# A change to a kernel

A Trainium2 kernel in raw Bass. Each change is traced through the code before it is run; then its result is given, and at the end why.

## The inputs

From the reference program:

~~~python
kernel_name = 'mk_prb_d1_jaxref_r4_87b623'
~~~

The reference program's inputs, by name, type and shape:

~~~text
L0_attn_x: float32 [16, 512, 256]
L0_attn_Wq: float32 [256, 256]
L0_attn_bq: float32 [256]
L0_attn_Wk: float32 [256, 256]
L0_attn_bk: float32 [256]
L0_attn_Wv: float32 [256, 256]
L0_attn_bv: float32 [256]
L0_attn_Wo: float32 [256, 256]
L0_attn_bo: float32 [256]
L0_ffn_gate_w: float32 [8, 256]
L0_ffn_beta: float32 [8]
L0_ffn_gate_proj_w: float32 [8, 256, 512]
L0_ffn_up_proj_w: float32 [8, 256, 512]
L0_ffn_down_proj_w: float32 [8, 512, 256]
L0_ffn_shared_gate_w: float32 [1, 256, 512]
L0_ffn_shared_up_w: float32 [1, 256, 512]
L0_ffn_shared_down_w: float32 [1, 512, 256]
~~~

## The kernel

This version passes the check below. Parts that the changes do not touch are left out, as marked.

~~~python
from contextlib import ExitStack
import concourse.bass as bass
from concourse import mybir
F32 = mybir.dt.float32
F32R = mybir.dt.float32r
BF16 = mybir.dt.bfloat16
F16 = mybir.dt.float16
U32 = mybir.dt.uint32
I32 = mybir.dt.int32
ALU = mybir.AluOpType
ACT = mybir.ActivationFunctionType
AX = mybir.AxisListType
# ... lines 13 to 19 left out
def moe_attention_layer(nc, x, wq_t, wk_t, wv_t, wo_t, bq, bk, bv, bo, gate_t, beta,
                        gate_w, up_w, down_w, sh_gate, sh_up, sh_down, out):
    B, S, D = x.shape
    E = gate_w.shape[0]
    M = gate_w.shape[2]
    KD = D // P
    MC = M // P
    T = S // P
    NT = B * T
    H = 16
    DH = D // H
    SCALE = 1.0 / float(DH) ** 0.5
    HG = 4
    G = H // HG
# ... lines 34 to 43 left out
    of = out.rearrange("b s d -> (b s) d")
# ... lines 45 to 50 left out
    with ctx:
# ... lines 52 to 57 left out
        split_arena = sb("split_arena", [P, SPLIT_WORDS], F32R)
# ... lines 59 to 73 left out
        before = sb("before", [P, P], BF16)
# ... lines 75 to 94 left out
        def hold(eng, semaphore, value):
            eng.wait_ge(semaphore, value)
            eng.sem_inc(s_passed, 1)
        def after(eng, semaphore, value):
            if not (isinstance(value, int) and value <= 0):
                eng.wait_ge(semaphore, value)
        def hold_after(eng, semaphore, value):
            if not (isinstance(value, int) and value <= 0):
                hold(eng, semaphore, value)
        def is_first(b):
            return isinstance(b, int) and b == 0
        def projected(eng):
            eng.drain().then_inc(s_proj, 1)
            eng.wait_ge(s_proj, 4)
# ... lines 109 to 252 left out
        def at(t, r, q, k):
            b = t + k
            if isinstance(b, int) and not 0 <= b < B:
# ... lines 256 to 259 left out
        def store_qk(sp, b, v, which=(0, 1)):
# ... lines 261 to 353 left out
        def p_tensor(pe):
# ... lines 355 to 378 left out
            def prefix(b):
                pe.wait_ge(p_mb, b + 1)
                pe.wait_ge(p_xlo, min(b + 3, B) if isinstance(b, int) else b + 3)
# ... lines 382 to 412 left out
            def turn(t, r, q):
# ... lines 414 to 433 left out
                if b is not None:
                    if isinstance(b, int) and b == 0:
# ... lines 436 to 450 left out
        def p_scalar(act):
# ... lines 452 to 455 left out
            def normalise(b, u, n):
                v = u % 2
                g, k = GROUP_OF[b]
                act.wait_ge(p_ln, LN * g + LN)
                after(act, p_xst[v], 16 * pairs(u, n))
                after(act, p_tr, b - 1)
                for a in range(T):
                    last = act.activation(p_xn[:, v, a, :], p_x[:, u, a, :], ACT.Identity,
                                          bias=shifted[:, g % 2, k * T + a:k * T + a + 1],
                                          scale=rstd[:, g % 2, k * T + a:k * T + a + 1])
                last.then_inc(p_xnr, 1)
                act.wait_ge(p_xnr, b + 1)
                act.dma_start(xn_d[ds(b * S, S), :].rearrange("(a p) d -> p a d", p=P),
                              p_xn[:, v, :, :]).then_inc(p_xst[v], 16)
# ... lines 470 to 500 left out
            def turn(t, r, q):
# ... lines 502 to 505 left out
                if old[0] is not None:
                    if isinstance(t, int) and t == 2:
# ... lines 508 to 520 left out
                if later[0] is not None:
                    normalise(*later)
                if isinstance(t, int) and t == -2:
# ... lines 524 to 530 left out
        def p_vector(dve):
# ... lines 532 to 545 left out
            def variance(g):
# ... lines 547 to 551 left out
                dve.tensor_tensor(part[:, 1, 0:w], m0, m1, ALU.subtract)
# ... lines 553 to 575 left out
            def choose(b, u):
                logits = p_v[:, u % 2, :, D:L]
                then, k = chain(p_rt, RT, b)
                if isinstance(b, int) and b == 0:
# ... lines 580 to 599 left out
            def allot(b):
# ... lines 601 to 611 left out
                then(dve.tensor_tensor(start[:, :], upto, need[:, :], ALU.subtract))
                then(dve.scalar_tensor_tensor(out=offset[:, :], in0=start[:, :], scalar=float(BLK), in1=behind[:, :],
                                              op0=ALU.mult, op1=ALU.subtract))
# ... lines 615 to 628 left out
            def rows_lo(b, u):
                for c in range(KD):
                    dve.wait_ge(p_xhi, 2 * b + c + 1)
                    last = dve.tensor_tensor(p_xt[:, u, 1, c, :], psum[:, c, :],
                                             p_xt[:, u, 0, c, :].bitcast(F32), ALU.subtract)
                last.then_inc(p_xlo, 1)
            def proj_lo(b, u, k):
                for m in range(KD):
                    dve.wait_ge(p_hi, 4 * b + 2 * k + m + 1)
                    dve.scalar_tensor_tensor(out=p_qk[:, u % 2, k, 1, m, :], in0=psum[:, 2 + 2 * k + m, :],
                                             scalar=bqk[:, k, m:m + 1],
                                             in1=p_qk[:, u % 2, k, 0, m, :].bitcast(F32),
                                             op0=ALU.add, op1=ALU.subtract).then_inc(p_lo, 1)
# ... lines 642 to 656 left out
            def split_weights():
                for n in range(2):
                    dve.wait_ge(s_whi, n + 1)
                    dve.tensor_tensor(wqk[:, 1, n, :, :].rearrange("p k n -> p (k n)"), wqk_raw[:, n, :],
                                      wqk[:, 0, n, :, :].rearrange("p k n -> p (k n)").bitcast(F32),
                                      ALU.subtract).then_inc(s_wlo, 1)
                dve.wait_ge(s_whi, 3)
                dve.tensor_tensor(wvg[:, 1, :, :], wvg_raw[:, :, :], wvg[:, 0, :, :].bitcast(F32),
                                  ALU.subtract).then_inc(s_wlo, 1)
# ... lines 666 to 703 left out
            def run_places():
# ... lines 705 to 718 left out
                dve.tensor_tensor(bare_at[:, 1:2], unit_id[:, 1:2], solo_at[:, 1:2], ALU.subtract)
# ... lines 720 to 756 left out
            def turn(t, r, q):
# ... lines 758 to 768 left out
                if isinstance(t, int) and t == -2:
# ... lines 770 to 773 left out
                if isinstance(t, int) and t == B:
# ... lines 775 to 787 left out
                if done[0] is not None and not (isinstance(t, int) and t == B):
# ... lines 789 to 854 left out
        def is_last(i):
            return isinstance(i, int) and i == ROUNDS
# ... lines 857 to 860 left out
        def run(i, k):
            if k == len(RUNS):
                i, k = i + 1, 0
            if is_last(i):
# ... lines 865 to 871 left out
        def over_runs(eng, body):
            with eng.Fori(0, ROUNDS - 1) as i:
# ... lines 874 to 881 left out
        b_h = split_take(2, MC, S)
        split_take(2 * 3 * 1024)
        b_cx = split_take(2, KD, S)
# ... lines 885 to 891 left out
        b_hf = plain_take(2, S)
# ... lines 893 to 896 left out
        b_uc = plain_take(2, S)
        b_zb = plain_take(2, S)
# ... lines 899 to 917 left out
        def c_sync(sp):
# ... lines 919 to 946 left out
            def body(i, k):
                if is_last(i):
# ... lines 949 to 959 left out
                if isinstance(i, int) and k == 2:
                    zero_bare()
                if isinstance(i, int) and k == 3:
                    load_shared()
            over_runs(sp, body)
        def c_gpsimd(pool):
# ... lines 966 to 975 left out
            def down_lo(i, k):
# ... lines 977 to 979 left out
                pool.tensor_tensor(c_w[:, v, 1, 2, :], c_raw[:, 2, :], c_w[:, v, 0, 2, :].bitcast(F32),
                                   ALU.subtract).then_inc(c_dlo, 1)
# ... lines 982 to 996 left out
            def body(i, k):
                if is_last(i):
# ... lines 999 to 1002 left out
                if not (isinstance(n, int) and n == NRUN - 2):
# ... lines 1004 to 1009 left out
        def c_tensor(pe):
# ... lines 1011 to 1019 left out
            def body(i, k):
# ... lines 1021 to 1033 left out
                if not is_last(i):
# ... lines 1035 to 1044 left out
        def c_scalar(act):
# ... lines 1046 to 1068 left out
            def body(i, k):
# ... lines 1070 to 1072 left out
                more = not is_last(i)
# ... lines 1074 to 1092 left out
                if isinstance(i, int) and i == ROUNDS - 1 and k == 2:
# ... lines 1094 to 1101 left out
        def c_vector(dve):
            def w_lo(v, piece, n):
                dve.wait_ge(c_whi, 3 * n + piece + 1)
                dve.tensor_tensor(c_w[:, v, 1, piece, :], c_raw[:, piece, :], c_w[:, v, 0, piece, :].bitcast(F32),
                                  ALU.subtract).then_inc(c_wlo, 1)
            def x_lo(v, n, wide):
                cols = S if wide else S // 2
                for c in range(KD):
                    dve.wait_ge(c_xhi, 2 * n + c + 1)
                    last = dve.tensor_tensor(c_xt[:, v, 1, c, 0:cols], psum[:, 4 + c, 0:cols],
                                             c_xt[:, v, 0, c, 0:cols].bitcast(F32), ALU.subtract)
                last.then_inc(c_xlo, 1)
            def shared_lo(j):
                dve.wait_ge(b_whi, j + 1)
                dve.scalar_tensor_tensor(out=b_w[:, 1, j, :], in0=b_raw[:, j, :], scalar=(0.5 if j == 2 else 1.0),
                                         in1=b_w[:, 0, j, :].bitcast(F32),
                                         op0=ALU.mult, op1=ALU.subtract).then_inc(b_wlo, 1)
# ... lines 1119 to 1124 left out
            dve.tensor_tensor(wo[:, 1, :, :], wo_raw[:, :, :], wo[:, 0, :, :].bitcast(F32), ALU.subtract)
# ... lines 1126 to 1131 left out
            def body(i, k):
# ... lines 1133 to 1135 left out
                more = not is_last(i)
                def hid_lo(m):
                    dve.wait_ge(c_hhi, 4 * n + m + 1)
                    dve.tensor_tensor(c_h[:, u, 1, m, 0:cols], c_hf[:, m % 2, 0:cols],
                                      c_h[:, u, 0, m, 0:cols].bitcast(F32), ALU.subtract).then_inc(c_hlo, 1)
# ... lines 1141 to 1174 left out
        b_hhi = sem("b_hidden_hi")
        b_hlo = sem("b_hidden_lo")
# ... lines 1177 to 1186 left out
        b_zl = [sem(f"b_denominators_moved{s}") for s in range(2)]
        b_ul = [sem(f"b_sums_moved{s}") for s in range(2)]
        b_rc = sem("b_reciprocal")
        b_rs = sem("b_reciprocal_stored")
        b_zbl = [sem(f"b_reciprocal_spread{c}") for c in range(2)]
        b_uz = sem("b_normalised")
        b_cs = sem("b_context_summed")
        b_chi = sem("b_context_hi")
        b_clo = sem("b_context_lo")
        b_yy = sem("b_rows_projected")
        b_stg = sem("b_staged")
        b_vts = sem("b_value_total_staged")
        b_ga = [sem(f"b_gathered{half}") for half in range(2)]
        b_sc = sem("b_routed_scaled")
        b_f = sem("b_routed_added")
        b_fin = sem("b_result_half_ready")
        b_st = sem("b_result_stored")
        LAG_TM, LAG_M, LAG_T, LAG_SEL, LAG_V, LAG_U = 5, 6, 8, 10, 14, 15
        LAG_RC, LAG_RS, LAG_SP, LAG_N, LAG_CH, LAG_CL = 17, 18, 19, 21, 22, 23
        def turns(eng, turn):
            turn(0)
            turn(1)
            with eng.Fori(2, B - 1) as t:
                turn(t)
            for t in range(B - 1, B + 2):
                turn(t)
        def valid(b):
            return not isinstance(b, int) or 0 <= b < B
        def due(t, h, lag):
            b = t + (h - lag) // H
            return (b, (h - lag) % H) if valid(b) else (None, None)
        def due_group(t, h, lag):
            b, r = due(t, h, lag)
            return (b, r // 4) if r is not None and r % 4 == 0 else (None, None)
        def due_chunk(t, h, lag):
            b, g = due_group(t, h, lag)
            return (b, g // 2) if g is not None and g % 2 == 1 else (None, None)
        def step_due(t, h, first):
            b, m = t - 1 + (h - first) // H, (h - first) % H
            return (b, m // 2) if m < 2 * MC and m % 2 == 0 and valid(b) else (None, None)
        def chunk_due(t, h):
            if h == 1 and valid(t - 2):
                return t - 2, 3
            if h in (11, 13, 15) and valid(t - 1):
                return t - 1, (h - 11) // 2
            return None, None
        def b_sync(sp):
            def load_v(b, g):
                s = g % 2
                hold_after(sp, b_vc, 4 * b + g - 1)
                sp.dma_start(b_vd[:, s, :, :], v_d[ds(b, 1), :, :, g * 64:(g + 1) * 64].rearrange(
                    "o p a c -> p (o a) c")).then_inc(b_ldv[s], 16)
            def store_reciprocal(b, c):
                hold(sp, b_rc, 2 * b + c + 1)
                sp.dma_start(rz_d[c, :, :].rearrange("h (k s) -> (h k) s", s=64), b_rz[0:64, c, :]).then_inc(b_rs, 16)
            def spread_reciprocal(b, c):
                hold(sp, b_rs, 16 * (2 * b + c) + 16)
                sp.dma_start(b_zb[:, c, :], rz_d[c, :, :].unsqueeze(1).to_broadcast([2 * HG, DH, S])
                             ).then_inc(b_zbl[c], 16)
            def turn(t):
                for h in range(H):
                    b, c = due_chunk(t, h, LAG_RS)
                    if b is not None:
                        store_reciprocal(b, c)
                    b, c = due_chunk(t, h, LAG_SP)
                    if b is not None:
                        spread_reciprocal(b, c)
                    if h in (3, 7) and valid(t):
                        load_qk(sp, t, (h + 5) // 4)
                    if h in (11, 15) and valid(t + 1):
                        load_qk(sp, t + 1, h // 15)
                    b, g = due_group(t, h, 7)
                    if b is not None:
                        load_v(b, g)
                    if h == 8 and valid(t):
                        hold_after(sp, b_tr, 2 * t)
                        sp.dma_start(b_x[:, :, :], xn_d[ds(t * S, S), :].rearrange("(a p) d -> p a d", p=P)
                                     ).then_inc(b_ldx, 16)
                    if h == 10 and valid(t - 1):
                        hold_after(sp, b_st, 16 * (t - 1))
# ... lines 1267 to 1272 stand in the diff
                v = b_pt[:, g % 2, 2 * p:2 * p + 2, :, :].rearrange("p r k s -> p (r k) s")
                pool.affine_select(out=v[:, 0:16:2, :], in_=v[:, 0:16:2, :], compare_op=ALU.is_ge, fill=0.0,
                                   base=0, pattern=[[0, 8], [1, P]], channel_multiplier=-1)
# ... lines 1276 to 1294 stand in the diff
                    hold(pool, b_f, 6 * b - 2 + 2 * half)
                if k == 0:
                    hold(pool, b_stg, b + 1)
                pool.indirect_dma_start(b_y[:, n, a, :], None, y_d,
                                        bass.IndirectOffsetOnAxis(b_ix[:, a, n:n + 1], 0)
                                        ).then_inc(b_ga[half], 16)
            def add_bias(b, half):
                v = b_o[:, 2 * half:2 * half + 2, :]
                pool.wait_ge(b_ldo, 16 * b + 16)
                pool.tensor_tensor(v, v, bo_sb[:, :].unsqueeze(1).to_broadcast([P, 2, D]), ALU.add).then_inc(b_f, 1)
            def add_routed(b, half, n):
                v = b_o[:, 2 * half:2 * half + 2, :]
                pool.wait_ge(b_sc, 8 * b + 4 * half + 4)
                pool.wait_ge(b_f, 6 * b + (half + 1 if n == 0 else 2 * half + 3))
                pool.tensor_tensor(v, v, b_y[:, n, 2 * half:2 * half + 2, :], ALU.add).then_inc(b_f, 1)
            def turn(t):
                for h in range(H):
                    b, r = due(t, h, LAG_SEL)
# ... lines 1313 to 1326 stand in the diff
                        gather(t - 1, h - 4)
                    if h in (13, 15) and valid(t - 1):
                        add_bias(t - 1, (h - 13) // 2)
                    if h == 15 and valid(t - 1):
                        for n in range(2):
                            add_routed(t - 1, 0, n)
            pool.wait_ge(c_dlo, NRUN)
            pool.wait_ge(b_wlo, 3)
            pool.memset(b_pt[:, :, :, 7, :].rearrange("p s r k -> p (s r) k"), 0.0).then_inc(b_zeroed, 1)
            pool.memset(b_v[:, :, :, :, 1].rearrange("p s a c -> p (s a c)"), 1.0).then_inc(b_zeroed, 1)
            pool.wait_ge(b_zeroed, 2)
            turns(pool, turn)
        def b_tensor(pe):
            def scores(b, r):
                g, p, half = r // 4, r % 4 // 2, r % 2
                if r % 4 == 0:
                    pe.wait_ge(b_ldqk[g], 128 * b + 128)
                for par in range(2):
                    rows = slice(64 * par, 64 * par + 48)
                    after(pe, b_mx, 32 * b + 2 * r + par - 1)
                    for i in (2 * half, 2 * half + 1):
                        cols = P if i == 0 else 2 * P
                        last = pe.matmul(psum[:, par, (i % 2) * 2 * P:(i % 2) * 2 * P + cols],
                                         b_q[rows, g, p, i * P:(i + 1) * P],
                                         b_k[rows, g, p, (i + 1) * P - cols:(i + 1) * P],
                                         start=True, stop=True)
                    last.then_inc(b_s, 1)
            def turn_maxima(b, g):
                pe.wait_ge(b_mx, 32 * b + 8 * g + 8)
                after(pe, b_nlo, 4 * b + g)
                if g == 0:
                    after(pe, b_xlo, 2 * b - 1)
                pe.transpose(psum[:, 5, 0:P], b_nm[:, g % 2, :], ident[:, :]).then_inc(b_nt, 1)
            def scores_t(b, r):
                g, p, half = r // 4, r % 4 // 2, r % 2
                if r % 4 == 0:
                    pe.wait_ge(b_ldm[g % 2], 16 * (2 * b + g // 2) + 16)
                    pe.wait_ge(b_ldl[g % 2], 16 * (2 * b + g // 2) + 16)
                after(pe, b_ex, 32 * b + 2 * r)
                for j in (2 * half, 2 * half + 1):
                    for par in range(2):
                        rows = slice(64 * par, 64 * par + 50)
                        cols = P if j == T - 1 else 2 * P
                        last = pe.matmul(psum[:, 2 + par, (j % 2) * 2 * P:(j % 2) * 2 * P + cols],
                                         b_k[rows, g, p, j * P:(j + 1) * P],
                                         b_q[rows, g, p, j * P:j * P + cols],
                                         start=True, stop=True)
                        if j % 2 == 1:
                            last.then_inc(b_t, 1)
            def values(b, g):
                s = g % 2
                if is_first(b) and g == 0:
                    pe.wait_ge(b_zeroed, 2)
                pe.wait_ge(b_vc, 4 * b + g + 1)
                pe.wait_ge(b_sel, 8 * b + 2 * g + 2)
                after(pe, b_ue, 4 * b + g)
                if g == 2:
                    pe.wait_ge(b_xlo, 2 * b + 2)
                for j in range(T):
                    n = 1 if j == T - 1 else 2
                    for r in range(HG):
                        last = pe.matmul(psum[32 * r:32 * r + 32, 4, j * P:(j + n) * P],
                                         b_v[:, s, j, DH * r:DH * (r + 1), :].rearrange("p d w -> p (d w)"),
                                         b_pt[:, s, r, 2 * j:2 * j + n, :],
                                         start=(j == 0), stop=(j == T - 1), skip_group_check=True)
                last.then_inc(b_pv, 1)
            def turn_rows(b, c):
                if c == 0:
                    pe.wait_ge(b_ldx, 16 * b + 16)
                    pe.wait_ge(b_nlo, 4 * b + 4)
                else:
                    pe.wait_ge(b_ue, 4 * b + 2)
                for a in range(T):
                    last = pe.transpose(psum[:, 5 - c, a * P:(a + 1) * P],
                                        b_x[:, a, c * P:(c + 1) * P], ident[:, :])
                last.then_inc(b_tr, 1)
            def gate_or_up(b, m, n):
                if n == 0:
                    if m == 0:
                        pe.wait_ge(b_xlo, 2 * b + 2)
# ... lines 1407 to 1419 left out
            def project_hidden(b, m, a):
                out = psum[:, 7 - a // 2, (a % 2) * D:(a % 2 + 1) * D]
                if a == 0:
                    pe.wait_ge(b_hlo, 4 * b + m + 1)
# ... lines 1424 to 1427 left out
                split_products(pe, out, [(lambda part: b_h[:, part, m, a * P:(a + 1) * P],
                                          lambda part: b_w[:, part, 2, m * D:(m + 1) * D])],
                               begins=(m == 0 and a % 2 == 0), ends=False)
            def project_context(b, c, a):
                out = psum[:, 7 - a // 2, (a % 2) * D:(a % 2 + 1) * D]
                if a == 0:
                    pe.wait_ge(b_clo, 2 * b + c + 1)
                last = split_products(pe, out, [(lambda part: b_cx[:, part, c, a * P:(a + 1) * P],
# ... lines 1436 to 1445 left out
            def turn(t):
                for h in range(H):
# ... lines 1448 to 1466 left out
        def b_scalar(act):
# ... lines 1468 to 1496 left out
            def copy_sums(b, g):
                act.wait_ge(b_pv, 4 * b + g + 1)
                after(act, b_zl[g % 2], 16 * (2 * b + g // 2))
                after(act, b_ul[g % 2], 16 * (2 * b + g // 2))
# ... lines 1501 to 1503 left out
                if g % 2 == 0:
                    after(act, b_clo, 2 * b + c - 1)
                act.dma_start(b_zc[at:at + 32, c, :], b_u[1:P:32, g % 2, :]).then_inc(b_zl[g % 2], 16)
                act.dma_start(b_uc[2 * at:2 * at + 64, c, :], b_u[0:P:2, g % 2, :]).then_inc(b_ul[g % 2], 16)
            def context_hi(b, c):
                act.wait_ge(b_uz, 2 * b + c + 1)
                act.wait_ge(b_vts, b + 1)
                act.activation(b_uc[:, c, :], b_uc[:, c, :], ACT.Identity, bias=b_vt[:, c:c + 1]).then_inc(b_cs, 1)
                act.wait_ge(b_cs, 2 * b + c + 1)
                act.copy(b_cx[:, 0, c, :], b_uc[:, c, :]).then_inc(b_chi, 1)
# ... lines 1514 to 1517 left out
            def hidden_hi(b, m):
                act.wait_ge(b_mul, 4 * b + m + 1)
                act.copy(b_h[:, 0, m, :], b_hf[:, m % 2, :]).then_inc(b_hhi, 1)
# ... lines 1521 to 1532 left out
            def stage_total(b):
                after(act, b_clo, 2 * b)
# ... lines 1535 to 1541 left out
            def turn(t):
                for h in range(H):
# ... lines 1544 to 1558 left out
                    b, m = chunk_due(t, h)
# ... lines 1560 to 1563 left out
                    if h == 5 and valid(t - 1):
                        stage_total(t - 1)
                    if h in (4, 5) and valid(t - 1):
                        rows_hi(t - 1, h - 4)
                    b, c = due_chunk(t, h, LAG_CH)
                    if b is not None:
                        context_hi(b, c)
                    for k in {12: (0, 1, 2), 14: (3, 4)}.get(h, ()):
                        if valid(t - 1):
                            scale_routed(t - 1, k)
                    for k in {0: (5, 6), 1: (7,)}.get(h, ()):
                        if valid(t - 2):
                            scale_routed(t - 2, k)
                    if h == 9 and valid(t - 2):
                        act.wait_ge(b_fin, 2 * (t - 2) + 2)
                        act.dma_start(of[ds((t - 2) * S, S), :].rearrange("(a p) d -> p a d", p=P),
                                      b_o[:, :, :]).then_inc(b_st, 16)
                    b, g = due_group(t, h, LAG_M)
                    if b is not None:
                        maxima_lo_out(b, g)
            turns(act, turn)
            act.wait_ge(b_st, 16 * B)
        def b_vector(dve):
            def masked_max(b, r):
                g, p, half = r // 4, r % 4 // 2, r % 2
                for par in range(2):
                    hold(dve, b_s, 32 * b + 2 * r + par + 1)
                    for i in (2 * half, 2 * half + 1):
                        cols, at = (P if i == 0 else 2 * P), (i % 2) * 2 * P
                        col = p * 4 + i
                        last = dve.tensor_tensor_reduce(
                            b_junk[:, 2 * par + i % 2, 0:cols], psum[:, par, at:at + cols],
                            mask[:, 2 * P - cols:2 * P], -1.0, 3e38, ALU.add, ALU.min,
                            b_nm[:, g % 2, 8 * par + col:8 * par + col + 1])
                    last.then_inc(b_mx, 1)
            def maxima_lo(b, g):
                dve.wait_ge(b_nhi, 4 * b + g + 1)
                after(dve, b_ldl[g % 2], 16 * (2 * b + g // 2))
                dve.tensor_tensor(b_m[0:16, g % 2, 1, :], psum[0:16, 5, 0:P],
                                  b_m[0:16, g % 2, 0, :].bitcast(F32), ALU.subtract).then_inc(b_nlo, 1)
            def gate_factor(b, m):
                dve.wait_ge(b_silu, 4 * b + m + 1)
                after(dve, b_mul, 4 * b + m)
                dve.scalar_tensor_tensor(out=b_gg[:, :], in0=b_sg[:, :], scalar=1.0, in1=psum[:, 7, :],
                                         op0=ALU.add, op1=ALU.mult).then_inc(b_gt, 1)
            def hidden(b, m):
                dve.wait_ge(b_up, 4 * b + m + 1)
                dve.wait_ge(b_gt, 4 * b + m + 1)
                after(dve, b_hlo, 4 * b + m - 1)
                dve.tensor_tensor(b_hf[:, m % 2, :], psum[:, 6, :], b_gg[:, :], ALU.mult).then_inc(b_mul, 1)
            def reciprocals(b, c):
                for s in range(2):
                    dve.wait_ge(b_zl[s], 16 * (2 * b + c) + 16)
                after(dve, b_rs, 16 * (2 * b + c - 1))
                dve.reciprocal(b_rz[0:64, c, :], b_zc[0:64, c, :]).then_inc(b_rc, 1)
            def rows_lo(b, c):
                dve.wait_ge(b_xhi, 2 * b + c + 1)
                dve.tensor_tensor(b_xt[:, 1, c, :], psum[:, 5 - c, :],
                                  b_xt[:, 0, c, :].bitcast(F32), ALU.subtract).then_inc(b_xlo, 1)
            def finish(b, half):
                dve.wait_ge(b_yy, 4 * b + 2 * half + 2)
                dve.wait_ge(b_f, 6 * b + 2 * half + 4)
                v = b_o[:, 2 * half:2 * half + 2, :].rearrange("p a d -> p (a d)")
                dve.tensor_tensor(v, psum[:, 7 - half, :], v, ALU.add).then_inc(b_fin, 1)
            def turn(t):
                for h in range(H):
                    b, r = due(t, h, 0)
                    if b is not None:
                        masked_max(b, r)
                    b, g = due_group(t, h, LAG_M)
                    if b is not None:
                        maxima_lo(b, g)
                    b, m = step_due(t, h, 10)
                    if b is not None:
                        hidden(b, m)
                    b, m = step_due(t, h, 9)
                    if b is not None:
                        gate_factor(b, m)
                    b, c = due_chunk(t, h, LAG_RC)
                    if b is not None:
# ... lines 1644 to 1649 stand in the diff
            turns(dve, turn)
        @block.sync
        def _(sp):
            p_sync(sp)
            c_sync(sp)
            b_sync(sp)
        @block.gpsimd
        def _(pool):
            p_gpsimd(pool)
            c_gpsimd(pool)
            b_gpsimd(pool)
        @block.scalar
        def _(act):
            p_scalar(act)
            projected(act)
            c_scalar(act)
            b_scalar(act)
        @block.vector
        def _(dve):
            p_vector(dve)
            projected(dve)
            c_vector(dve)
            b_vector(dve)
        @block.tensor
        def _(pe):
            p_tensor(pe)
            projected(pe)
            c_tensor(pe)
            b_tensor(pe)
def kernel(**inputs):
    import numpy as _np
    import concourse.bacc as _bacc
    from concourse.bass_utils import run_bass_kernel_spmd as _run
    pre = {n: _np.asarray(a) for n, a in inputs.items()}
    laid = {
        "x": pre["L0_attn_x"],
        "wq_t": pre["L0_attn_Wq"].T, "wk_t": pre["L0_attn_Wk"].T,
        "wv_t": pre["L0_attn_Wv"].T, "wo_t": pre["L0_attn_Wo"].T,
        "bq": pre["L0_attn_bq"], "bk": pre["L0_attn_bk"], "bv": pre["L0_attn_bv"], "bo": pre["L0_attn_bo"],
        "gate_t": pre["L0_ffn_gate_w"].T, "beta": pre["L0_ffn_beta"],
        "gate_w": pre["L0_ffn_gate_proj_w"], "up_w": pre["L0_ffn_up_proj_w"],
        "down_w": pre["L0_ffn_down_proj_w"],
        "sh_gate": pre["L0_ffn_shared_gate_w"], "sh_up": pre["L0_ffn_shared_up_w"],
        "sh_down": pre["L0_ffn_shared_down_w"],
    }
    nc = _bacc.Bacc("TRN2", target_bir_lowering=False, num_devices=1)
    arrays, args = {}, []
    for name, a in laid.items():
        a = _np.ascontiguousarray(a)
        arrays[f"in_{name}"] = a
        args.append(nc.dram_tensor(f"in_{name}", a.shape, mybir.dt.from_np(a.dtype), kind="ExternalInput").ap())
    args.append(nc.dram_tensor("out_0", pre["L0_attn_x"].shape, F32, kind="ExternalOutput").ap())
    moe_attention_layer(nc, *args)
    r = _run(nc, [arrays], core_ids=[0])
    return r.results[0]["out_0"]
~~~

## The check

Each version is built for the chip and then run in the instruction-level simulator with its race detector on. The run must end, and the outputs must be finite and agree with the reference within bounds. A version can fail by a data race, a semaphore race, a deadlock, NaN or inf, wrong values, a read of memory that it has not written, or a refusal by the build. The simulator fills memory that was never written with NaN and refuses most reads of bytes that still belong to an earlier tile.

## Change 1, to the kernel above

~~~diff
--- before.py
+++ after.py
@@ -1267,6 +1267,21 @@
                         sp.dma_start(b_o[:, :, :], xf[ds((t - 1) * S, S), :].rearrange("(a p) d -> p a d", p=P)
                                      ).then_inc(b_ldo, 16)
             turns(sp, turn)
+        def normalise(eng, b, c):
+            for s in range(2):
+                eng.wait_ge(b_ul[s], 16 * (2 * b + c) + 16)
+            eng.wait_ge(b_zbl[c], 16 * b + 16)
+            eng.tensor_tensor(b_uc[:, c, :], b_uc[:, c, :], b_zb[:, c, :], ALU.mult).then_inc(b_uz, 1)
+        def context_lo(eng, b, c):
+            eng.wait_ge(b_chi, 2 * b + c + 1)
+            eng.tensor_tensor(b_cx[:, 1, c, :], b_uc[:, c, :], b_cx[:, 0, c, :].bitcast(F32),
+                               ALU.subtract).then_inc(b_clo, 1)
+        def hidden_lo(eng, b, m):
+            eng.wait_ge(b_hhi, 4 * b + m + 1)
+            eng.tensor_tensor(b_h[:, 1, m, :], b_hf[:, m % 2, :], b_h[:, 0, m, :].bitcast(F32),
+                               ALU.subtract).then_inc(b_hlo, 1)
+        def is_last(b):
+            return isinstance(b, int) and b == B - 1
         def b_gpsimd(pool):
             def zero_masked(b, g, p):
                 hold(pool, b_ex, 32 * b + 8 * g + 4 * p + 4)
@@ -1276,19 +1291,6 @@
                 pool.affine_select(out=v[:, 1:16:2, :], in_=v[:, 1:16:2, :], compare_op=ALU.is_ge, fill=0.0,
                                    base=0, pattern=[[0, 8], [-1, P]], channel_multiplier=1
                                    ).then_inc(b_sel, 1)
-            def normalise(b, c):
-                for s in range(2):
-                    pool.wait_ge(b_ul[s], 16 * (2 * b + c) + 16)
-                pool.wait_ge(b_zbl[c], 16 * b + 16)
-                pool.tensor_tensor(b_uc[:, c, :], b_uc[:, c, :], b_zb[:, c, :], ALU.mult).then_inc(b_uz, 1)
-            def context_lo(b, c):
-                pool.wait_ge(b_chi, 2 * b + c + 1)
-                pool.tensor_tensor(b_cx[:, 1, c, :], b_uc[:, c, :], b_cx[:, 0, c, :].bitcast(F32),
-                                   ALU.subtract).then_inc(b_clo, 1)
-            def hidden_lo(b, m):
-                pool.wait_ge(b_hhi, 4 * b + m + 1)
-                pool.tensor_tensor(b_h[:, 1, m, :], b_hf[:, m % 2, :], b_h[:, 0, m, :].bitcast(F32),
-                                   ALU.subtract).then_inc(b_hlo, 1)
             def gather(b, k):
                 half, a, n = k // 4, k // 2, k % 2
                 if k % 4 == 0 and not is_first(b):
@@ -1313,14 +1315,14 @@
                     if b is not None and r % 2 == 0:
                         zero_masked(b, r // 4, r % 4 // 2)
                     b, c = due_chunk(t, h, LAG_N)
-                    if b is not None:
-                        normalise(b, c)
+                    if b is not None and not is_last(b):
+                        normalise(pool, b, c)
                     b, c = due_chunk(t, h, LAG_CL)
-                    if b is not None:
-                        context_lo(b, c)
+                    if b is not None and not is_last(b):
+                        context_lo(pool, b, c)
                     b, m = chunk_due(t, h - 1) if h > 0 else chunk_due(t - 1, H - 1)
-                    if b is not None:
-                        hidden_lo(b, m)
+                    if b is not None and not is_last(b):
+                        hidden_lo(pool, b, m)
                     if h in (3, 5) and valid(t - 2):
                         add_routed(t - 2, 1, (h - 3) // 2)
                     if 4 <= h < 12 and valid(t - 1):
@@ -1644,6 +1646,15 @@
                         reciprocals(b, c)
                     if h in (4, 5) and valid(t - 1):
                         rows_lo(t - 1, h - 4)
+                    b, c = due_chunk(t, h, LAG_N)
+                    if b is not None and is_last(b):
+                        normalise(dve, b, c)
+                    b, c = due_chunk(t, h, LAG_CL)
+                    if b is not None and is_last(b):
+                        context_lo(dve, b, c)
+                    b, m = chunk_due(t, h - 1) if h > 0 else chunk_due(t - 1, H - 1)
+                    if b is not None and is_last(b):
+                        hidden_lo(dve, b, m)
                     if h in (7, 8) and valid(t - 2):
                         finish(t - 2, h - 7)
             dve.wait_ge(b_nz, 1)
~~~

### Trace

1. The diff, hunk by hunk.
 - Hunk 1 (after `b_sync`) adds four functions at the level of `b_gpsimd`. These are `normalise(eng, b, c)` (`b_ul`, `b_zbl`, `b_uc`, `b_zb`, `b_uz`), `context_lo(eng, b, c)` (`b_chi`, `b_cx`, `b_uc`, `b_clo`), `hidden_lo(eng, b, m)` (`b_hhi`, `b_h`, `b_hf`, `b_hlo`) and `is_last(b)`, which tests `b == B - 1`.
 - Hunk 2 removes the three local helpers from `b_gpsimd`.
 - Hunk 3 makes the Pool turn skip those three pieces for the last batch.
 - Hunk 4 adds the three pieces to the Vector turn, for the last batch only, before `finish`.

2. Operands. Vector now runs `tensor_tensor` on `b_uc`, `b_zb`, `b_cx`, `b_h` and `b_hf`. These are the buffers Pool used, full-height SBUF views, and neither input is in PSUM. The inputs are full-partition slices, so both start in quadrant 0 and the Trainium skill's different-quadrant hang for two SBUF inputs does not arise. Legal.

3. Who runs the last batch? In the loop `eng.Fori(2, B - 1)` the turn is not an int and reaches at most B-2. A piece with b = t, t-1 or t-2 there is never B-1. The static turns B-1, B and B+1 carry int batches, so B-1 is recognised on both engines. Each piece of B-1 is issued once, by Vector. Closed by `isinstance(b, int) and b == B - 1`.

4. `b_hlo` now has two incrementing engines. Can Vector's increment for (B-1, 0) stand in for Pool's for (B-2, 3)? Chunk 0 of B-1 gets its `hidden` at h = 10 of turn B, `hidden_hi` at 11 and `hidden_lo` at 12. At h = 12 `hidden(B-1, 1)` comes first on Vector and waits `after(dve, b_hlo, 4 * b + m - 1)`, that is 4(B-1). So Pool's last increment is in before Vector's first. Closed by that wait.

5. `b_uz`. Count slots from the start of batch B-2, 16 to a turn.
 - Pool's `normalise(B-2, 1)` falls at slot 12 + 21 = 33, and Scalar's `context_hi(B-2, 1)`, which waits for its increment, at 34.
 - Vector's `normalise(B-1, 0)` falls at 16 + 4 + 21 = 41 and needs both `b_ul` counts, so `copy_sums(B-1, 1)` must have run.
 - If `copy_sums` stands at `LAG_U` = 15, it falls at slot 35, behind the `context_hi` wait in Scalar's program. Its call is left out, so that slot rests on the lag's name.

6. `b_clo`. Vector's `context_lo(B-1, 0)` waits for `b_chi` from `context_hi(B-1, 0)` at slot 42. Scalar's `stage_total(B-1)` at turn B, h = 5 (slot 37) first waits `after(act, b_clo, 2 * b)` = 2(B-1), which covers all of Pool's increments. Ordered.

7. Does Vector's own order block? In turn B, h = 9 holds `normalise(B-1, 0)`; its reciprocal was at slot 16 + 4 + 17 = 37, h = 5, earlier on Vector.
 - `hidden(B-1, 2)` at h = 14 needs `b_hlo` at 4(B-1)+1, from `hidden_lo(B-1, 0)` at h = 12.
 - `hidden(B-1, 3)` at h = 0 of turn B+1 needs the increment made at h = 14.
 - `context_lo(B-1, 1)` falls at turn B+1, h = 3, before `finish` at h = 7.
 - `hidden(B-1, 1)` stands before `hidden_lo(B-1, 0)`, so Tensor must not ask for `b_hlo` of chunk 0 before its up product of chunk 1. Tensor's turn is left out. Nothing printed shows a cycle here.

8. The new names. `normalise` also exists inside `p_scalar`, as a local function of that scope, so Scalar's call `normalise(*later)` finds its own. `context_lo` and `hidden_lo` collide with nothing printed; `c_vector` has `hid_lo`. These close.

9. `is_last` is another matter. The kernel already has, at the same indentation inside `with ctx:`, `def is_last(i): return isinstance(i, int) and i == ROUNDS`. Does the second definition replace the first? Both are locals of `moe_attention_layer`, one variable. The functions that use it (`run`, `c_sync`, `c_gpsimd`, `c_tensor`, `c_scalar`, `c_vector`) look it up when called. Their calls stand at the bottom, `p_sync(sp); c_sync(sp); b_sync(sp)` and the like, after both definitions have executed. Every expert-phase test therefore becomes `i == B - 1`. No parameter or local shadows it.

10. What this does to the expert phase. The loop `eng.Fori(0, ROUNDS - 1)` gives a register index, so both tests are false there. The static indices come after it; the printed lines name `ROUNDS - 1`, and `ROUNDS` through the old `is_last`. Only `ROUNDS == B - 1` would leave the behaviour unchanged; the value of `ROUNDS` is left out.
 - If `ROUNDS` equals B, the round `ROUNDS - 1` is taken for the tail: its bodies lose the work guarded by `more` and `if not is_last(i)`, and `run` takes its tail branch early.
 - Otherwise the true tail `ROUNDS` is treated as an ordinary run and asks for a run after the last one.

11. The consequence for waits. Expert semaphores are counted by run: `dve.wait_ge(c_whi, 3 * n + piece + 1)`, `dve.wait_ge(c_xhi, 2 * n + c + 1)`, `dve.wait_ge(c_hhi, 4 * n + m + 1)`, and Pool later needs `pool.wait_ge(c_dlo, NRUN)`.
 - Pool's ordinary body skips the look-ahead only at `n == NRUN - 2`. A tail with n = NRUN - 1 passes that test and works for a run NRUN that does not exist.
 - Dropped work in a round taken for the tail leaves such counts short for good, and an extra run waits for producers past the end. Either can stop an engine.
 - The branch bodies are left out, so a static index past a weight array, refused while building, or wrong values from a tail in the wrong shape remain possible.

12. Weighing. The last-batch move itself is sound as far as the printed lines show. The certain fact is the rebinding of `is_last`, which changes end-of-loop handling on all engines of the expert phase, well before the attention code that was moved. The forecast is a failure there, most likely engines left waiting on per-run counts never reached, with a build refusal over an out-of-range run next. A pass needs `ROUNDS` to equal B - 1.

Verdict before the run: it deadlocks (chance of passing: 10 in 100).

### Result

The version failed with a data race.

~~~text
RaceCondition: Single-core race (core 0)
WRITE(split_arena) without proper synchronization with prior op READ(split_arena) which is PE instruction #5053, but this WRITE is only synchronized with PE instructions through #5030. The current op is SDMA packets on HWDGE queue of SP (qSPDynamicHW) engines 0,1,2,3,4,5,6,7,8,9,10,11,12,13,14,15 (#248 on engine 0).
Prior Instruction I-10976 :  PE Matmult out=[dt.float32@psum_set+3072:[[4096, 128], [1, 256]]] in=[dt.float32r@split_arena_set+9216:[[29696, 128], [1, 256]], dt.float32r@split_arena_set+23552:[[29696, 128], [1, 128]]] start_tensor_calc=False stop_tensor_calc=False tile_size=(128, 128) tile_position=(0, 0) 
Current Instruction I-702 :  SP DMACopy out=[dt.float32@split_arena_set+23552:[[29696, 16], [512, 2], [1, 512]]] in=[dt.float32@q_d_set+131072:[[1024, 16], [32768, 2], [1, 512]]] queue=qSPDynamicHW mode=Copy oob_is_err=True cce_op=AluOpType.bypass single_packet=False ant_dge_precooked=True  update:S[b_qk_loaded2]+=16
~~~

## Trying a fix

Step 9 found it: the second `is_last` rebinds the expert phase's. The `b_qk_loaded2` DMA, covered only through PE #5030, overwrites `split_arena` at 23552 while PE #5053 may still read it, likely an expert matmul after mishandled tail tests. The batch test needs its own name.

~~~diff
--- before.py
+++ after.py
@@ -1281,5 +1281,5 @@
             eng.tensor_tensor(b_h[:, 1, m, :], b_hf[:, m % 2, :], b_h[:, 0, m, :].bitcast(F32),
                                ALU.subtract).then_inc(b_hlo, 1)
-        def is_last(b):
+        def is_last_batch(b):
             return isinstance(b, int) and b == B - 1
         def b_gpsimd(pool):
@@ -1316,11 +1316,11 @@
                         zero_masked(b, r // 4, r % 4 // 2)
                     b, c = due_chunk(t, h, LAG_N)
-                    if b is not None and not is_last(b):
+                    if b is not None and not is_last_batch(b):
                         normalise(pool, b, c)
                     b, c = due_chunk(t, h, LAG_CL)
-                    if b is not None and not is_last(b):
+                    if b is not None and not is_last_batch(b):
                         context_lo(pool, b, c)
                     b, m = chunk_due(t, h - 1) if h > 0 else chunk_due(t - 1, H - 1)
-                    if b is not None and not is_last(b):
+                    if b is not None and not is_last_batch(b):
                         hidden_lo(pool, b, m)
                     if h in (3, 5) and valid(t - 2):
@@ -1648,11 +1648,11 @@
                         rows_lo(t - 1, h - 4)
                     b, c = due_chunk(t, h, LAG_N)
-                    if b is not None and is_last(b):
+                    if b is not None and is_last_batch(b):
                         normalise(dve, b, c)
                     b, c = due_chunk(t, h, LAG_CL)
-                    if b is not None and is_last(b):
+                    if b is not None and is_last_batch(b):
                         context_lo(dve, b, c)
                     b, m = chunk_due(t, h - 1) if h > 0 else chunk_due(t - 1, H - 1)
-                    if b is not None and is_last(b):
+                    if b is not None and is_last_batch(b):
                         hidden_lo(dve, b, m)
                     if h in (7, 8) and valid(t - 2):
~~~

With `is_last_batch`, the expert phase tests `ROUNDS` again, and its tail and closing waits return to those of the passing kernel. The Vector move stays and adds no increments. The risk is a fault the race hid: `b_uz` or `b_clo` changing engine, or Vector blocking before `hidden_lo(B - 1, 0)` if Tensor's left-out order asks for it early. The printed waits order the hand-over, so a pass is likely. Chance of passing: 88 in 100.

The patched version passed the check.

The run confirms that giving the batch test its own name clears the race and that the Vector move passes; it was not run on a chip. It does not identify the reader as an expert matmul or show the wait that was lost: the try's "likely" and "closing waits return" rest on left-out lines. Step 5's argument for `b_uz` rests on the place of `copy_sums` in Scalar's turn, and that call is left out. The patch cures the fault and gives up no part of the change. No other printed place needs mending.

## Why change 1 failed

Python scoping decides: a name bound twice in one function is one variable, and nested functions read it when they are called. Before the change `is_last` was bound once, with `ROUNDS`, so the phase bodies found the true tail. After the change their tests ask for `B - 1`, and the SP load in the message was ordered only after PE #5030, not after the read by PE #5053. The lines that gave the missing order are left out.

A chip is exposed too: the Trainium skill calls unsynchronised access to one memory a real hazard, and DMA and TensorE are independent. No run on a chip was made, so damage there is not shown.

The trace in hindsight. Steps 11 and 12 went wrong on the effect: "most likely engines left waiting on per-run counts never reached". A changed tail was assumed to leave some wait short; no step asked what a missing or early wait would expose. `b_h = split_take(2, MC, S)` and the lines beside it show attention buffers carved from an arena, and `c_sync(sp)` followed directly by `b_sync(sp)` shows no printed barrier between phases on SP, so expert-tail waits are natural guards for reused bytes. The exact guard is left out, so race against deadlock could only be weighed.

Step 11's "works for a run NRUN that does not exist" is also unproved, since the rest of that body is left out. SP did reach the attention phase, which shows only that SP itself was not stuck in the expert phase. Step 12's "a failure there" also misses the place: the access that the detector refused is an attention load. The build refusal that steps 11 and 12 held possible is refuted by the run. Step 10's "Otherwise" is too narrow: with `ROUNDS` equal to B, `is_last(ROUNDS)` is false as well, so the true tail loses its test in that case too.

Slot counts in steps 4 to 7 recount correctly. Step 7's open question about Tensor's order is settled for the simulator by the patched version, which keeps the same moves and ends.

To carry over. When a change adds a name inside one large function, check whether that function already binds the same name in the same scope, and whether code that runs after the new binding still needs the old meaning. If the name selects a phase's tail, check buffers the next phase reuses as well as missing counts.
